# A change to a kernel

A Trainium2 kernel in Tile for eight cores. Each change is traced through the code before it is run; then its result is given, and at the end why.

## The inputs

From the reference program:

~~~python
kernel_name = 'mk_adaln_d1_jaxref_r8_333ef6'
~~~

The reference program's inputs, by name, type and shape, before any split over the cores:

~~~text
L0_attn_x: bfloat16 [16, 256, 128]
L0_attn_A_log: bfloat16 [64]
L0_attn_WB: bfloat16 [64, 128]
L0_attn_bB: bfloat16 [64]
L0_attn_WC: bfloat16 [64, 128]
L0_attn_bC: bfloat16 [64]
L0_attn_Wd: bfloat16 [1, 128]
L0_attn_bd: bfloat16 [1]
L0_attn_Wo: bfloat16 [128, 64]
L0_attn_bo: bfloat16 [128]
L0_ffn_centroids: bfloat16 [64, 128]
L0_ffn_expert_biases: bfloat16 [64]
L0_ffn_Ws_up: bfloat16 [128, 64]
L0_ffn_Ws_down: bfloat16 [64, 128]
L0_ffn_W_up: bfloat16 [64, 128, 64]
L0_ffn_W_down: bfloat16 [64, 64, 128]
L0_c: bfloat16 [16, 128]
L0_wmod: bfloat16 [128, 768]
~~~

## The kernel

This version passes the check below.

~~~python
import concourse.bass as bass
import concourse.tile as tile
from concourse import mybir
from concourse.masks import make_identity
F32 = mybir.dt.float32
BF16 = mybir.dt.bfloat16
ACT = mybir.ActivationFunctionType
ALU = mybir.AluOpType
AX = mybir.AxisListType
EPS_LN = 1e-5
EPS = 1e-6
def input_shard_spec():
    ax = ("core_a", "core_b", "hbm")
    return {"L0_attn_x": (ax, None, None), "L0_c": (ax, None)}
def kernel(tc, ins, outs):
    nc = tc.nc
    V, S, G, T = nc.vector, nc.scalar, nc.gpsimd, nc.tensor
    x = ins["L0_attn_x"]
    out = outs[0]
    ET = mybir.EngineType
    with (
        tc.tile_pool(name="w", bufs=1) as wp,
        tc.tile_pool(name="a", bufs=1) as ap,
        tc.tile_pool(name="dram", bufs=1, space=bass.MemoryType.DRAM) as dp,
        tc.tile_pool(name="pu", bufs=2, space=bass.MemoryType.PSUM) as pu,
        tc.tile_pool(name="px", bufs=1, space=bass.MemoryType.PSUM) as px,
        tc.tile_pool(name="pm", bufs=2, space=bass.MemoryType.PSUM) as pm,
        nc.allow_non_contiguous_dma("small weights"),
        tc.manual_schedule(engines={ET.PE, ET.Activation, ET.DVE, ET.Pool, ET.SP}),
    ):
        def sb(shape, dt, name):
            return wp.tile(shape, dt, name=name)
        def col(name):
            return ins[name].rearrange("(n o) -> n o", o=1)
        x_sb = sb([128, 2, 2, 128], BF16, "x_sb")
        xv = x.rearrange("b (c p j) d -> b p c (j d)", c=2, j=2)
        cT = sb([128, 2], BF16, "cT")
        wmod = sb([128, 768], BF16, "wmod")
        wstk = sb([128, 128], BF16, "wstk")
        wo = sb([128, 64], BF16, "wo")
        eb1 = sb([1, 64], BF16, "eb1")
        wsu = sb([128, 64], BF16, "wsu")
        wsd = sb([64, 128], BF16, "wsd")
        wup = sb([128, 64, 64], BF16, "wup")
        wdn = sb([128, 32, 128], BF16, "wdn")
        wdn_src = ins["L0_ffn_W_down"].rearrange("(q a) f d -> (a f) q d", a=2)
        wup_src = ins["L0_ffn_W_up"].rearrange("e d f -> d e f")
        cWd, cbd, cA, cbB, cbo = (sb([128, 1], BF16, n) for n in ("cWd", "cbd", "cA", "cbB", "cbo"))
        def twice(t):
            return t.rearrange("(b p) ... -> b p ...", b=2)
        for b in range(2):
            (nc.sync if b == 0 else nc.gpsimd).dma_start(out=x_sb[b * 64:(b + 1) * 64].rearrange("p c j d -> p c (j d)"), in_=xv[b])
        nc.scalar.dma_start(out=cT[:], in_=ins["L0_c"].rearrange("b d -> d b"))
        nc.scalar.dma_start(out=wmod[:], in_=ins["L0_wmod"][:, :])
        nc.sync.dma_start(out=wstk[0:64, :], in_=ins["L0_attn_WB"][:, :])
        nc.sync.dma_start(out=wstk[64:128, :], in_=ins["L0_ffn_centroids"][:, :])
        nc.sync.dma_start(out=cWd[:], in_=ins["L0_attn_Wd"].rearrange("o n -> n o"))
        nc.sync.dma_start(out=cbd[:], in_=ins["L0_attn_bd"].rearrange("(o n) -> o n", o=1).to_broadcast([128, 1]))
        for a in range(2):
            nc.sync.dma_start(out=cA[a * 64:(a + 1) * 64, :], in_=col("L0_attn_A_log"))
        nc.sync.dma_start(out=wo[:], in_=ins["L0_attn_Wo"][:, :])
        for a in range(2):
            nc.sync.dma_start(out=cbB[a * 64:(a + 1) * 64, :], in_=col("L0_attn_bB"))
        nc.sync.dma_start(out=cbo[:], in_=col("L0_attn_bo"))
        nc.sync.dma_start(out=eb1[:], in_=ins["L0_ffn_expert_biases"].rearrange("(o n) -> o n", o=1))
        nc.sync.dma_start(out=wsu[:], in_=ins["L0_ffn_Ws_up"][:, :])
        nc.sync.dma_start(out=wsd[:], in_=ins["L0_ffn_Ws_down"][:, :])
        for i in range(4):
            nc.sync.dma_start(out=wup[:, i * 16:(i + 1) * 16, :], in_=wup_src[:, i * 16:(i + 1) * 16, :])
        for i in range(2):
            nc.sync.dma_start(out=wdn[:, i * 16:(i + 1) * 16, :], in_=wdn_src[:, i * 16:(i + 1) * 16, :])
        S.preload_act_table_set("silu_and_others")
        idf = sb([128, 128], F32, "idf")
        make_identity(nc, idf[:])
        junk = sb([128, 512], BF16, "junk")
        V.memset(junk[:], 0.0)
        lneps = sb([128, 1], F32, "lneps")
        V.memset(lneps[:], -13.815510557964274)
        mhalf = sb([128, 2], F32, "mhalf")
        V.memset(mhalf[:], -0.5)
        ones64 = sb([64, 64], BF16, "ones64")
        V.memset(ones64[:], 1.0)
        ones1 = sb([1, 128], BF16, "ones1")
        V.memset(ones1[:], 1.0)
        cum = ap.tile([128, 257], F32, name="cum")
        V.memset(cum[:, 0:1], 0.0)
        idb = sb([128, 128], BF16, "idb")
        V.tensor_copy(out=idb[:], in_=idf[:])
        warm_ps = px.tile([128, 512], F32, name="warm_ps", tag="y0")
        def warm(n, cols=512, t=None):
            t = warm_ps if t is None else t
            for _ in range(n):
                T.matmul(t[:, 0:cols], lhsT=junk[:, 0:128], rhs=junk[:, 0:cols], start=True, stop=True)
        warm(9)
        st1 = sb([128, 2, 2, 6], F32, "st1")
        mv1 = sb([128, 2, 2, 2], F32, "mv1")
        r1 = sb([128, 2, 2], F32, "r1")
        def stats(src, st, mv, r, c):
            for j in range(2):
                V.bn_stats(out=st[:, c, j, :], in_=src(j))
            for j in range(2):
                V.bn_aggr(out=mv[:, c, j, :], in_=st[:, c, j, :])
            V.tensor_scalar(out=r[:, c, :], in0=mv[:, c, :, 1], scalar1=EPS_LN, scalar2=None, op0=ALU.add)
            G.tensor_tensor(out=r[:, c, :], in0=r[:, c, :], in1=mhalf[:], op=ALU.pow)
        sc = sb([128, 2], F32, "sc")
        S.activation(sc[:], cT[:], ACT.Silu)
        S.preload_act_table_set("softplus")
        h1 = [[sb([128, 128], F32, f"h1{c}{j}") for j in range(2)] for c in range(2)]
        h1T = [[sb([128, 64, 2], F32, f"h1T{c}{b}") for b in range(2)] for c in range(2)]
        hl = sb([128, 4], BF16, "hl")
        mod = sb([128, 6, 2], F32, "mod")
        ca1 = sb([128, 2], F32, "ca1")
        mb = pu.tile([128, 2, 512], F32, name="mb", tag="up")
        h1T_ps = [[mb[:, b, 0:128].rearrange("p (j t) -> p j t", j=2) for b in range(2)], None]
        wt_ps = px.tile([128, 128], BF16, name="wt_ps", tag="y1")
        mod_ps = pm.tile([128, 6, 2], F32, name="mod_ps", tag="m")
        wbT = sb([128, 64], F32, "wbT")
        cen2 = sb([128, 2, 64], F32, "cen2")
        wdr = sb([128, 64], F32, "wdr")
        def norm1(c):
            for j in range(2):
                V.tensor_scalar(out=h1[c][j][:], in0=x_sb[:, c, j, :], scalar1=mv1[:, c, j, 0:1], scalar2=r1[:, c, j:j + 1],
                                op0=ALU.subtract, op1=ALU.mult)
        def tr1(c):
            if c == 1:
                t = [pm.tile([128, 2, 64], F32, name=f"h1p{b}", tag="m") for b in range(2)]
                h1T_ps[1] = [t[0][:], t[1][:]]
            for b in range(2):
                for j in range(2):
                    T.transpose(h1T_ps[c][b][:, j], h1[c][j][b * 64:(b + 1) * 64, :], idf[b * 64:(b + 1) * 64, b * 64:(b + 1) * 64])
        def evac1(c):
            V.tensor_scalar(out=h1T[c][0][:].rearrange("p t j -> p j t"), in0=h1T_ps[c][0],
                            scalar1=ca1[:, 0:1], scalar2=mod[:, 0, 0:1], op0=ALU.mult, op1=ALU.add)
            S.activation(h1T[c][1][:].rearrange("p t j -> p j t"), h1T_ps[c][1], ACT.Identity,
                         bias=mod[:, 0, 1:2], scale=ca1[:, 1:2])
        stats(lambda j: x_sb[:, 0, j, :], st1, mv1, r1, 0)
        V.tensor_copy(out=hl[:, 0:2], in_=sc[:])
        V.tensor_sub(out=hl[:, 2:4], in0=sc[:], in1=hl[:, 0:2])
        stats(lambda j: x_sb[:, 1, j, :], st1, mv1, r1, 1)
        T.transpose(wt_ps[:], wstk[:], idb[:])
        S.copy(out=wbT[:], in_=wt_ps[:, 0:64])
        for i in (1, 0, 2, 3, 4, 5):
            for k in range(2):
                T.matmul(mod_ps[:, i, :], lhsT=wmod[:, i * 128:(i + 1) * 128], rhs=hl[:, 2 * k:2 * k + 2], start=(k == 0), stop=(k == 1))
        S.activation(ca1[:], mod_ps[:, 1, :], ACT.Identity, bias=1.0)
        S.copy(out=mod[:], in_=mod_ps[:])
        norm1(0)
        G.tensor_copy(out=wdr[:], in_=cWd[:].to_broadcast([128, 64]))
        colf = sb([128, 3], F32, "colf")
        G.tensor_copy(out=colf[:, 0:1], in_=cbd[:])
        tr1(0)
        warm(2, 256)
        evac1(0)
        Ap = sb([128, 1], F32, "Ap")
        S.activation(Ap[:], cA[:], ACT.Softplus)
        norm1(1)
        db = pu.tile([128, 2, 512], F32, name="db", tag="up")
        dl_ps, bt_ps = db[:, 0, 0:256], db[:, 1, 0:256]
        dlt = ap.tile([128, 256], F32, name="dlt")
        cs = [slice(c * 128, (c + 1) * 128) for c in range(2)]
        def proj(dst, w, c):
            for b in range(2):
                T.matmul(dst[b * 64:(b + 1) * 64, cs[c]], lhsT=w[:], rhs=h1T[c][b][:].rearrange("p t j -> p (t j)"),
                         start=True, stop=True)
        proj(dl_ps, wdr, 0)
        warm(1, 256)
        tr1(1)
        warm(2, 256)
        S.activation(dlt[:, cs[0]], dl_ps[:, cs[0]], ACT.Softplus, bias=colf[:, 0:1])
        evac1(1)
        proj(dl_ps, wdr, 1)
        S.activation(dlt[:, cs[1]], dl_ps[:, cs[1]], ACT.Softplus, bias=colf[:, 0:1])
        warm(1)
        proj(bt_ps, wbT, 0)
        proj(bt_ps, wbT, 1)
        S.preload_act_table_set("exp_and_others")
        A = sb([128, 1], F32, "A")
        Ah = sb([128, 1], F32, "Ah")
        cb1 = sb([128, 2], F32, "cb1")
        G.tensor_scalar(out=cb1[:], in0=mod[:, 4, :], scalar1=1.0, scalar2=None, op0=ALU.add)
        gm = mod[:].rearrange("p (h i) b -> p h i b", h=2)[:, :, 2, :]
        gs = sb([128, 2, 2], F32, "gs")
        G.tensor_scalar(out=gs[:], in0=gm, scalar1=0.0, scalar2=2.0, op0=ALU.is_ge, op1=ALU.mult)
        G.tensor_scalar(out=gs[:], in0=gs[:], scalar1=-1.0, scalar2=None, op0=ALU.add)
        gx = sb([128, 2, 2], F32, "gx")
        G.tensor_tensor(out=gx[:], in0=gs[:], in1=gm, op=ALU.mult)
        G.tensor_scalar(out=gx[:], in0=gx[:], scalar1=0.25, scalar2=None, op0=ALU.max)
        gt = sb([128, 2, 2], F32, "gt")
        G.tensor_tensor(out=gt[:], in0=gs[:], in1=gx[:], op=ALU.mult)
        wos = sb([128, 2, 64], F32, "wos")
        for b in range(2):
            G.tensor_scalar(out=wos[:, b, :], in0=wo[:], scalar1=gt[:, 0, b:b + 1], scalar2=None, op0=ALU.mult)
        G.tensor_copy(out=colf[:, 2:3], in_=cbo[:])
        gabo = sb([128, 2], F32, "gabo")
        G.tensor_scalar(out=gabo[:], in0=gt[:, 0, :], scalar1=colf[:, 2:3], scalar2=None, op0=ALU.mult)
        G.tensor_copy(out=colf[:, 1:2], in_=cbB[:])
        bcol = sb([128, 2, 2, 64], F32, "bcol")
        G.tensor_copy(out=bcol[:, 0], in_=gabo[:].unsqueeze(2).to_broadcast([128, 2, 64]))
        G.tensor_copy(out=bcol[:, 1], in_=gt[:, 1, :].unsqueeze(2).to_broadcast([128, 2, 64]))
        woT_ps = pm.tile([128, 128], F32, name="woT_ps", tag="m")
        T.transpose(woT_ps[:], wos[:].rearrange("p b n -> p (b n)"), idf[:])
        gb_ps = pm.tile([128, 128], F32, name="gb_ps", tag="m")
        T.matmul(gb_ps[:], lhsT=bcol[:, 1].rearrange("p b t -> p (b t)"), rhs=idf[:], start=True, stop=True)
        sel = sb([32, 16, 128], BF16, "sel")
        G.tensor_copy(out=sel[:].rearrange("e q (a f) -> e (q a) f", a=2), in_=idf[0:32, 0:32].unsqueeze(2).to_broadcast([32, 32, 64]))
        def a_t(nm):
            return [ap.tile([128, 128], F32, name=f"{nm}{c}") for c in range(2)]
        th, E_, Ct, C2, t1, t2, rd, z, ss = (a_t(n) for n in ("th", "E_", "Ct", "C2", "t1", "t2", "rd", "z", "ss"))
        Q = [ap.tile([128, 64, 2], F32, name=f"Q{c}") for c in range(2)]
        V.tensor_tensor_scan(out=cum[:, 1:129], data0=dlt[:, cs[0]], data1=dlt[:, cs[0]],
                             initial=0.0, op0=ALU.add, op1=ALU.bypass)
        V.tensor_scalar(out=A[:], in0=Ap[:], scalar1=-1.0, scalar2=None, op0=ALU.mult)
        V.tensor_scalar(out=Ah[:], in0=Ap[:], scalar1=-0.5, scalar2=None, op0=ALU.mult)
        V.tensor_tensor_scan(out=cum[:, 129:257], data0=dlt[:, cs[1]], data1=dlt[:, cs[1]],
                             initial=cum[:, 128:129], op0=ALU.add, op1=ALU.bypass)
        iA = sb([128, 1], F32, "iA")
        V.tensor_scalar(out=iA[:], in0=A[:], scalar1=EPS, scalar2=None, op0=ALU.add)
        V.reciprocal(out=iA[:], in_=iA[:])
        woT = sb([128, 128], F32, "woT")
        for i in range(2):
            V.tensor_copy(out=cen2[:, i, :], in_=wt_ps[:, 64:128])
        x2_ps = [px.tile([128, 2, 128], F32, name=f"x2_ps{c}", tag=f"y{c}") for c in range(2)]
        S.activation(Ct[0][:], cum[:, cs[0]], ACT.Exp, scale=A[:])
        for c in range(2):
            S.activation(th[c][:], dlt[:, cs[c]], ACT.Tanh, scale=Ah[:])
            S.activation(E_[c][:], dlt[:, cs[c]], ACT.Exp, scale=A[:])
        S.activation(C2[0][:], Ct[0][:], ACT.Square)
        S.activation(Ct[1][:], cum[:, cs[1]], ACT.Exp, scale=A[:])
        S.activation(C2[1][:], Ct[1][:], ACT.Square)
        S.preload_act_table_set("sigmoid_and_others")
        S.activation(rd[1][:], cum[:, cs[1]], ACT.Sigmoid, scale=Ap[:], bias=lneps[:])
        gbB = sb([128, 128], F32, "gbB")
        S.copy(out=gbB[:], in_=gb_ps[:])
        for c in range(2):
            T.matmul(x2_ps[c][:], lhsT=idb[:], rhs=x_sb[:, c], start=True, stop=False, skip_group_check=True)
            T.matmul(x2_ps[c][:], lhsT=bcol[:, 0].rearrange("p b t -> p (b t)"), rhs=idf[:].unsqueeze(1).to_broadcast([128, 2, 128]),
                     start=False, stop=False, skip_group_check=True)
        def q_mm(c):
            for j in range(2):
                for b in range(2):
                    T.matmul(x2_ps[c][b * 64:(b + 1) * 64, j, :], lhsT=Q[c][b * 64:(b + 1) * 64, :, j], rhs=woT[b * 64:(b + 1) * 64, :],
                             start=False, stop=(j == 1), skip_group_check=True)
        def w_a(c):
            V.scalar_tensor_tensor(out=t1[c][:], in0=E_[c][:], scalar=1.0, in1=th[c][:], op0=ALU.add, op1=ALU.mult)
        def w_b(c):
            V.tensor_scalar(out=t1[c][:], in0=t1[c][:], scalar1=1.0, scalar2=-1.0, op0=ALU.add, op1=ALU.add)
        def w_c(c):
            V.scalar_tensor_tensor(out=t2[c][:], in0=bt_ps[:, cs[c]], scalar=colf[:, 1:2], in1=t1[c][:], op0=ALU.add, op1=ALU.mult)
        def s_b(c):
            V.tensor_tensor_scan(out=ss[c][:], data0=z[c][:], data1=z[c][:],
                                 initial=0.0 if c == 0 else ss[0][:, 127:128], op0=ALU.add, op1=ALU.bypass)
        def s_c(c):
            V.scalar_tensor_tensor(out=Q[c][:].rearrange("p t j -> p (t j)"), in0=ss[c][:], scalar=iA[:], in1=C2[c][:],
                                   op0=ALU.mult, op1=ALU.mult)
        V.tensor_copy(out=woT[:], in_=woT_ps[:])
        V.tensor_scalar(out=rd[0][:], in0=Ct[0][:], scalar1=EPS, scalar2=None, op0=ALU.add)
        V.reciprocal(out=rd[0][:], in_=rd[0][:])
        w_a(0)
        w_a(1)
        w_b(0)
        w_b(1)
        w_c(0)
        w_c(1)
        V.tensor_mul(out=z[0][:], in0=t2[0][:], in1=rd[0][:])
        s_b(0)
        s_c(0)
        q_mm(0)
        V.scalar_tensor_tensor(out=z[1][:], in0=rd[1][:], scalar=1.0 / EPS, in1=t2[1][:], op0=ALU.mult, op1=ALU.mult)
        s_b(1)
        s_c(1)
        q_mm(1)
        st2 = sb([128, 2, 2, 6], F32, "st2")
        mv2 = sb([128, 2, 2, 2], F32, "mv2")
        r2 = sb([128, 2, 2], F32, "r2")
        x2 = [sb([128, 2, 128], F32, f"x2{c}") for c in range(2)]
        h2 = [[sb([128, 128], F32, f"h2{c}{j}") for j in range(2)] for c in range(2)]
        h2T = [sb([128, 2, 2, 64], F32, f"h2T{c}") for c in range(2)]
        h2Tb = sb([128, 2, 2, 2, 64], BF16, "h2Tb")
        def ln2_a(c):
            stats(lambda j: x2_ps[c][:, j, :], st2, mv2, r2, c)
            S.copy(out=x2[c][:], in_=x2_ps[c][:])
        def ln2_b(c):
            for j in range(2):
                V.tensor_scalar(out=h2[c][j][:], in0=x2[c][:, j, :], scalar1=mv2[:, c, j, 0:1], scalar2=r2[:, c, j:j + 1],
                                op0=ALU.subtract, op1=ALU.mult)
        def ln2_c(c):
            if c == 0:
                h2T_ps = [pm.tile([128, 2, 64], F32, name=f"h2T_ps{b}", tag="m") for b in range(2)]
            else:
                hb_ = pu.tile([128, 2, 512], F32, name="hb_", tag="up")
                h2T_ps = [hb_[:, b, 0:128].rearrange("p (j t) -> p j t", j=2) for b in range(2)]
            for b in range(2):
                for j in range(2):
                    T.transpose(h2T_ps[b][:, j], h2[c][j][b * 64:(b + 1) * 64, :], idf[b * 64:(b + 1) * 64, b * 64:(b + 1) * 64])
            V.tensor_scalar(out=h2T[c][:, :, 0, :], in0=h2T_ps[0][:, :],
                            scalar1=cb1[:, 0:1], scalar2=mod[:, 3, 0:1], op0=ALU.mult, op1=ALU.add)
            S.activation(h2T[c][:, :, 1, :], h2T_ps[1][:, :], ACT.Identity, bias=mod[:, 3, 1:2], scale=cb1[:, 1:2])
            S.copy(out=h2Tb[:, c], in_=h2T[c][:])
        sg = sb([128, 2, 2, 64], F32, "sg")
        m8 = sb([128, 2, 2, 8], F32, "m8")
        br = sb([128, 2, 2, 64], F32, "br")
        w_ = sb([128, 2, 2, 64], BF16, "w_")
        ws = sb([128, 2, 2], F32, "ws")
        cwT = sb([64, 2, 256], BF16, "cwT")
        cwd = [dp.tile([64, 256], BF16, name=f"cwd{c}") for c in range(2)]
        cwb = sb([128, 2, 32, 256], BF16, "cwb")
        def aff(c):
            af_ps = px.tile([128, 2, 2, 64], F32, name="af_ps", tag=f"y{c}")
            for j in range(2):
                T.matmul(af_ps[:, j], lhsT=h2T[c][:, j].rearrange("p b t -> p (b t)"), rhs=cen2[:], start=(j == 0), stop=False,
                         skip_group_check=True)
            T.matmul(af_ps[:, :, 1, :], lhsT=ones1[:], rhs=eb1[:].unsqueeze(1).to_broadcast([1, 2, 64]), start=False, stop=True,
                     skip_group_check=True)
            S.activation(sg[:, c], af_ps[:, :, 0, :], ACT.Sigmoid)
            return af_ps
        def route_m(c, af_ps):
            for j in range(2):
                V.max(out=m8[:, c, j, :], in_=af_ps[:, j, 1, :])
            for j in range(2):
                V.match_replace(out=br[:, c, j, :], in_to_replace=m8[:, c, j, :], in_values=af_ps[:, j, 1, :], imm_value=-3.0e38)
        def route_a(c):
            V.scalar_tensor_tensor(out=w_[:, c], in0=br[:, c], scalar=-2.0e38, in1=sg[:, c], op0=ALU.is_le, op1=ALU.mult)
        def route_n(c):
            V.tensor_reduce(out=ws[:, c], in_=w_[:, c], axis=AX.X, op=ALU.add)
            V.tensor_scalar(out=ws[:, c], in0=ws[:, c], scalar1=1e-8, scalar2=None, op0=ALU.add)
            V.reciprocal(out=ws[:, c], in_=ws[:, c])
        def route_b(c):
            cwT_ps = pm.tile([64, 2, 128], BF16, name="cwT_ps", tag="m")
            for j in range(2):
                T.transpose(cwT_ps[:, j, :], w_[:, c, j, :], idb[:])
            V.tensor_copy(out=cwT[:, c], in_=cwT_ps[:].rearrange("e j t -> e (j t)"))
            nc.sync.dma_start(out=cwd[c][:], in_=cwT[:, c])
        def spread(c, qs):
            for q0, q1 in zip(qs[:-1], qs[1:]):
                for a in range(2):
                    src = cwd[c][:].rearrange("(o q a) t -> o q a t", a=2, o=1)[:, q0:q1, a, :]
                    nc.sync.dma_start(out=cwb[a * 64:(a + 1) * 64, c, q0:q1, :], in_=src.to_broadcast([64, q1 - q0, 256]))
        wm = pm.tile([128, 512], F32, name="wm", tag="m")
        ln2_a(0)
        warm(4, t=wm)
        ln2_a(1)
        ln2_b(0)
        ln2_c(0)
        ln2_b(1)
        ln2_c(1)
        wm = pm.tile([128, 512], F32, name="wm", tag="m")
        warm(2, t=wm)
        af0 = aff(0)
        route_m(0, af0)
        warm(1, t=wm)
        af1 = aff(1)
        S.preload_act_table_set("silu_and_others")
        mine = sb([128, 2, 2, 128], BF16, "mine")
        every = sb([128, 2, 8, 256], BF16, "every")
        sl = sb([128, 2, 33, 256], BF16, "sl")
        wup2 = wup[:].rearrange("p (q a) f -> p q (a f)", a=2)
        rhs = [h2Tb[:, c].rearrange("p j b t -> p (j b t)") for c in range(2)]
        y_ps = [px.tile([128, 2, 128], F32, name=f"y_ps{c}", tag=f"y{c}") for c in range(2)]
        def up(i):
            c, q0 = i // 8, (i % 8) * 4
            u = pu.tile([128, 4, 256], F32, name="u", tag="up")
            for q in range(4):
                T.matmul(u[:, q, :], lhsT=wup2[:, q0 + q, :], rhs=rhs[c], start=True, stop=True)
            S.activation(sl[:, c, q0:q0 + 4, :], u[:], ACT.Silu)
        def mul(i):
            c, q0 = i // 8, (i % 8) * 4
            V.tensor_mul(out=sl[:, c, q0:q0 + 4, :], in0=sl[:, c, q0:q0 + 4, :], in1=cwb[:, c, q0:q0 + 4, :])
        def down(i):
            c, q0 = i // 8, (i % 8) * 4
            for q in range(q0, q0 + 4):
                for j in range(2):
                    T.matmul(y_ps[c][:, j, :], lhsT=sl[:, c, q, j * 128:(j + 1) * 128], rhs=wdn[:, q, :], start=(q == 0 and j == 0),
                             stop=(q == 31 and j == 1), skip_group_check=True)
        def shared_up(c):
            ups = pm.tile([64, 256], F32, name="ups", tag="m")
            T.matmul(ups[:], lhsT=wsu[:], rhs=rhs[c], start=True, stop=True)
            S.activation(sl[0:64, c, 32, :], ups[:], ACT.Silu)
        def shared_down(c):
            s_ps = pm.tile([64, 256], F32, name="s_ps", tag="m")
            T.matmul(s_ps[:], lhsT=ones64[:], rhs=cwT[:, c], start=True, stop=True)
            V.scalar_tensor_tensor(out=sl[0:64, c, 32, :], in0=s_ps[:], scalar=1e-8, in1=sl[0:64, c, 32, :], op0=ALU.add, op1=ALU.mult)
            for j in range(2):
                T.matmul(y_ps[c][:, j, :], lhsT=sl[0:64, c, 32, j * 128:(j + 1) * 128], rhs=wsd[:], start=False, stop=False,
                         skip_group_check=True)
        def finish(c):
            yg = ap.tile([128, 2, 128], F32, name="yg")
            V.tensor_tensor(out=yg[:], in0=y_ps[c][:], in1=gbB[:].unsqueeze(1).to_broadcast([128, 2, 128]), op=ALU.mult)
            for j in range(2):
                V.scalar_tensor_tensor(out=mine[:, c, j], in0=yg[:, j], scalar=ws[:, c, j:j + 1], in1=x2[c][:, j],
                                       op0=ALU.mult, op1=ALU.add)
        NB = 3
        def bc(i):
            for h in range(2):
                b_ps = pm.tile([128, 2, 256], F32, name="b_ps", tag="m")
                q0 = i * 4 + h * 2
                for q in range(2):
                    T.matmul(b_ps[:, q, :], lhsT=sel[:, q0 + q, :], rhs=cwT[0:32, 0], start=True, stop=True)
                V.tensor_mul(out=sl[:, 0, q0:q0 + 2, :], in0=sl[:, 0, q0:q0 + 2, :], in1=b_ps[:])
        route_a(0)
        up(0)
        route_b(0)
        spread(0, (4 * NB, 16, 24))
        route_m(1, af1)
        route_a(1)
        up(1)
        wm2 = pm.tile([128, 512], F32, name="wm2", tag="m")
        warm(2, t=wm2)
        route_b(1)
        spread(0, (24, 32))
        spread(1, (0, 8, 16, 24, 32))
        up(2)
        bc(0)
        up(3)
        bc(1)
        down(0)
        up(4)
        bc(2)
        down(1)
        route_n(0)
        route_n(1)
        up(5)
        down(2)
        up(6)
        shared_up(0)
        shared_up(1)
        up(7)
        dn = 3
        for i in range(8, 16):
            up(i)
            mul(dn)
            down(dn)
            dn += 1
            if dn == 8:
                finish(0)
            if i == 8:
                shared_down(0)
        mul(dn)
        shared_down(1)
        while dn < 16:
            if dn > 11:
                mul(dn)
            down(dn)
            dn += 1
        finish(1)
        ov = out.rearrange("(r b) (c p j) d -> b c p r (j d)", b=2, c=2, j=2)
        for c in range(2):
            with tc.collective(replica_groups=[list(range(8))], shared_outs=[every[:, c]], sems=1) as cc:
                (recv,) = cc.sems
                cc.remote_dma_broadcast_einops(every[:, c], mine[:, c].rearrange("p j d -> p (j d)"), remote_sem=recv,
                                               repeat="R p f -> S p R f")
                cc.wait_inc(recv, 16, acquire=[every[:, c]])
            for b, eng in ((0, nc.sync), (1, nc.scalar)):
                eng.dma_start(out=ov[b, c], in_=every[b * 64:(b + 1) * 64, c])
~~~

## The check

Each version is built for the chip and then run in the instruction-level simulator with its race detector on. The run must end, and the outputs must be finite and agree with the reference within bounds. A version can fail by a data race, a semaphore race, a deadlock, NaN or inf, wrong values, a read of memory that it has not written, or a refusal by the build. The simulator fills memory that was never written with NaN and refuses most reads of bytes that still belong to an earlier tile. Tile gives a tile its slot at its first write; tiles of one tag take their slots in the order in which the code first writes them, while other ready work may be reordered; a deadlock over slots is found when the kernel is built.

## Change 1, to the kernel above

~~~diff
--- before.py
+++ after.py
@@ -375,10 +375,11 @@
             ups = pm.tile([64, 256], F32, name="ups", tag="m")
             T.matmul(ups[:], lhsT=wsu[:], rhs=rhs[c], start=True, stop=True)
             S.activation(sl[0:64, c, 32, :], ups[:], ACT.Silu)
-        def shared_down(c):
+        def shared_mul(c):
             s_ps = pm.tile([64, 256], F32, name="s_ps", tag="m")
             T.matmul(s_ps[:], lhsT=ones64[:], rhs=cwT[:, c], start=True, stop=True)
             V.scalar_tensor_tensor(out=sl[0:64, c, 32, :], in0=s_ps[:], scalar=1e-8, in1=sl[0:64, c, 32, :], op0=ALU.add, op1=ALU.mult)
+        def shared_down(c):
             for j in range(2):
                 T.matmul(y_ps[c][:, j, :], lhsT=sl[0:64, c, 32, j * 128:(j + 1) * 128], rhs=wsd[:], start=False, stop=False,
                          skip_group_check=True)
@@ -412,35 +413,39 @@
         bc(0)
         up(3)
         bc(1)
+        up(4)
         down(0)
-        up(4)
         bc(2)
-        down(1)
         route_n(0)
         route_n(1)
         up(5)
+        down(1)
+        up(6)
         down(2)
-        up(6)
         shared_up(0)
         shared_up(1)
+        mul(3)
         up(7)
-        dn = 3
-        for i in range(8, 16):
+        mul(4)
+        down(3)
+        shared_mul(0)
+        up(8)
+        mul(5)
+        down(4)
+        shared_down(0)
+        shared_mul(1)
+        for i in range(9, 16):
             up(i)
-            mul(dn)
-            down(dn)
-            dn += 1
-            if dn == 8:
+            mul(i - 3)
+            down(i - 4)
+            if i == 12:
+                shared_down(1)
+            if i == 13:
                 finish(0)
-            if i == 8:
-                shared_down(0)
-        mul(dn)
-        shared_down(1)
-        while dn < 16:
-            if dn > 11:
-                mul(dn)
-            down(dn)
-            dn += 1
+        for i in range(12, 16):
+            if i > 12:
+                mul(i)
+            down(i)
         finish(1)
         ov = out.rearrange("(r b) (c p j) d -> b c p r (j d)", b=2, c=2, j=2)
         for c in range(2):
~~~

### Trace

1. Hunks in order.
 - Hunk 1 splits `shared_down(c)`. `shared_mul(c)` keeps the `s_ps` tile (tag "m"), its matmul on `ones64`/`cwT`, and the VectorE multiply into `sl[0:64, c, 32, :]`. The new `shared_down(c)` keeps only two matmuls into `y_ps[c]`.
 - Hunk 2, first part: `up(4)` moves before `down(0)`, `down(1)` after `up(5)`, `down(2)` after `up(6)`. Tags "up", "m" and bank `y0` are involved.
 - Hunk 2, second part: the `dn` loop becomes written-out calls for `mul(3..5)`, `down(3..4)`, `up(8)`, then a loop over 9..15 and a tail over 12..15. `finish(0)` and both shared calls move.
 - No shape, DMA, collective or semaphore line changes.

2. Coverage of `up`, `mul` and `down`, run by hand. Written out: `up(0)` to `up(8)`, `bc(0..2)`, `mul(3)`, `mul(4)`, `mul(5)`, `down(0)` to `down(4)`.
 - Loop: i=9 gives `up(9)`, `mul(6)`, `down(5)`. i=10 gives `mul(7)`, `down(6)`. i=11 gives `mul(8)`, `down(7)`. i=12 gives `mul(9)`, `down(8)`. i=13 gives `mul(10)`, `down(9)`. i=15 gives `mul(12)`, `down(11)`.
 - Tail: i=12 skips the multiply and runs `down(12)`; i=13, 14, 15 run `mul` and `down`.
 - So `mul` covers 3..15 once, `bc` covers 0..2, `up` and `down` cover 0..15 once. No block is scaled twice or missed.

3. Is each block scaled before it is consumed? `down(0)` follows `bc(0)`, `down(1)` follows `bc(1)`, `down(2)` follows `bc(2)`. `mul(3)` precedes `down(3)`, `mul(4)` precedes `down(4)`, `mul(5)` stands four calls before `down(5)`. In the loop `mul(i - 3)` runs one trip ahead of `down(i - 4)`: `mul(8)` at i=11, `down(8)` at i=12. `mul(12)` at i=15 precedes the tail's `down(12)`. Likewise `up(k)` precedes every `mul(k)`: `up(9)` at i=9, `mul(9)` at i=12. The generated dependencies therefore see write, multiply, read in the right order.

4. Does `mul(3)` read written bytes of `cwb`? It reads `cwb[:, 0, 12:16, :]`. `spread(0, (4 * NB, 16, 24))` starts at 12 and writes both 64-partition halves, followed by 24..32. `spread(1, ...)` covers 0..32. All of these are issued before `up(2)`, which the diff leaves alone. The columns 0..11 for c=0 are never written, and no `mul(0..2)` exists to read them.

5. Accumulation in `y_ps[0]`. `down(0)` issues `start=(q == 0 and j == 0)`, q=0, j=0, clearing that bank's written-bits; the j=1 half then overwrites where bits are clear. The Trainium skill's PSUM page states that only bits of that 2 KiB bank and the touched quadrants are cleared, and that a matmul without the flag adds where the bit is set. `y_ps[c]` is 2×128×4 = 1024 bytes, in its own bank. The shared matmuls for c=0 come after `down(4)` with `start=False`, so both halves add. The closing `stop` is in `down(7)`, q=31, at i=11, later than the shared part.

6. Could `shared_down(1)` now come before the start of `y_ps[1]`? Its call is under `if i == 12:`, and the line above it in that trip is `down(i - 4)`, which is `down(8)`: c=1, q0=0, with the start matmul. The order is start, then shared add. `down(9)` onwards continue, and `down(15)` ends the group. A shared call one trip earlier would have come before the start; this placement does not.

7. `finish(0)` at i=13 reads `y_ps[0]`. The last write was `down(7)` at i=11; the shared part came even earlier. It also reads `ws[:, 0]` from `route_n(0)`, `gbB` and `x2[0]`, all written before. During the read TensorE writes `y_ps[1]` and `u`, which lie in other banks, since two live tiles do not share one. `finish(1)` follows the tail's `down(15)`. Its `yg` reuses the single buffer after `finish(0)`'s readers, which are earlier on the same VectorE order.

8. Shared activation. `shared_up(0)` and `shared_up(1)` write `sl[0:64, c, 32, :]` before `up(7)`. `shared_mul(0)` follows `down(3)` and `shared_down(0)` follows `down(4)`; `shared_mul(1)` precedes the loop and `shared_down(1)` is at i=12. Every consumer stands after its multiply. `cwT[:, 1]`, read by `shared_mul(1)`, is written in `route_b(1)`, well before. Index 32 is outside every `q0:q0 + 4` range (max 31), so `mul` and `down` never touch it. Operands are as before: one PSUM input on VectorE, the other SBUF.

9. Slots of tag "m" (two). Order from `bc(2)`: two `b_ps`, `ups` for 0, `ups` for 1, `s_ps` for 0, `s_ps` for 1. Each needs the tile two before it released: `ups` 0 and 1 wait for `bc(2)`'s two multiplies; `s_ps` 0 waits for the `Silu` of `ups` 0; `s_ps` 1 for that of `ups` 1. Those readers precede the new tile's matmul in program order. Is there a cycle with in-order queues? TensorE at `s_ps` 0 waits on ScalarE's shared `Silu`, which waits on matmuls already ahead on TensorE. No later instruction is needed.

10. Slots of tag "up" (two, two banks each). `up(4)` now precedes `down(0)`: it needs the tile of `up(2)`, freed by the `Silu` in `up(2)`. ScalarE there depends only on TensorE matmuls earlier in the order. `up(6)` before `down(2)` needs `up(4)`'s `Silu`; the same holds through i=15, where `up(13)`'s `Silu` frees the slot. VectorE waits only for earlier `Silu`s, `b_ps`, `s_ps` or the spread DMAs. All edges point backwards in written order, which rules out a cycle under `manual_schedule`.

11. Tags "y0" and "y1". `y_ps[0]` is first written at `down(0)`, after `sg[:, 0]` and `route_m(0, af0)` have read the older `af_ps`. `y_ps[1]` is first written at `down(8)`; its predecessor was read by `route_m(1, af1)` long before. No older tile is read after its slot is taken.

12. Names and space: `dn` has no remaining use; `shared_mul` is defined before its calls; no new tile was added. Tail indices reach `mul(15)`, q0=28..31, within 33.

13. Weighing. No fault emerged. The riskiest placement is `shared_down(1)` against the start of bank `y1`, closed by `down(i - 4)` equal to `down(8)` just above it at i=12. Next is `finish(0)`, closed by `down(7)` at i=11. Sums are merely reordered in fp32, which the bounds should absorb. The forecast is that the version will pass.

Verdict before the run: it passes the check (chance of passing: 95 in 100).

### Result

The version passed the check.

## Why change 1 passed

A near version read memory that it had not written, or went out of bounds:

~~~text
concourse.bass_interp.WorkerFailure: Worker process crashed during simulation: 1 (exit code 1), 2 (exit code 1), 3 (exit code 1), 4 (exit code 1), 5 (exit code 1), 6 (exit code 1), 7 (exit code 1), 8 (exit code 1)
Worker 1 raised RuntimeError: Attempt to read data for psum tensor y_ps1_459 (id: 20) accessed memory that's potentially conflicting with
- af_ps_449 (line 308, id: 18)
(The other workers' errors are in this exception's `raised`, and on stderr.)
~~~

From that version to this one:

~~~diff
--- before.py
+++ after.py
@@ -439,5 +439,5 @@
             mul(i - 3)
             down(i - 4)
-            if i == 9:
+            if i == 12:
                 shared_down(1)
             if i == 13:
~~~

The tightest place is the shared expert's add into `y_ps[1]`. Its two matmuls in `shared_down(1)` run with `start=False`, so they add where the bank's written-bits are set. `y_ps[1]` has tag `y1`, whose earlier tile is `af_ps` from `aff(1)`. Only `down(8)` opens the new group, with `start=(q == 0 and j == 0)` at q=0, j=0. In the loop `down(i - 4)` reaches 8 at i=12, and the line `if i == 12:` puts `shared_down(1)` directly after it.

The near version had `if i == 9:`. On that trip `down(i - 4)` is `down(5)`, which writes `y_ps[0]`. The shared matmuls thus became the first accesses to `y_ps[1]`, three trips before its start. The message names exactly that: a read of `y_ps1_459` conflicting with `af_ps_449`.

The deciding rule is the PSUM rule of the Trainium skill: without the first-matmul flag a matmul adds where the written-bit is set, and the flag clears the bits of the whole bank over the quadrants written. The message shows the checker refusing the read. On a chip (not run) `down(8)` would probably discard the early shared sum without an error.

The other moves hold: `mul(i - 3)` stays a trip ahead of `down(i - 4)`, and `finish(0)` at i=13 follows `down(7)` at i=11.

The trace in hindsight. Step 6 decided it, placing `down(8)` ahead of `shared_down(1)` in trip i=12; the near version's refusal bears out that this order is what matters. One count is false. Step 3 says `mul(5)` "stands four calls before `down(5)`". The calls after `mul(5)` are `down(4)`, `shared_down(0)`, `shared_mul(1)`, `up(9)`, `mul(6)`, `down(5)`, so it stands six calls before. The order claimed there still holds. Step 10's list of what VectorE waits for is too short: `finish(0)` and `finish(1)` also wait for the matmuls up to `down(7)` and `down(15)`; these stand earlier in the written order, so its conclusion holds. The pass settles the doubt about slots of "m" and "up" in steps 9 and 10, and the reordered sums of step 13, for the simulator. No step rested on left-out lines.

To carry over. When a `start=False` matmul is moved within a rescheduled PSUM accumulation, find the loop trip that issues that bank's `start=True` matmul and check that the moved one comes after it, and before the evacuation.
